# A change to a kernel

A Trainium2 kernel in raw Bass. Each change is traced through the code before it is run; then its result is given, and at the end why.

## The inputs

From the reference program:

~~~python
kernel_name = 'mk_gnn_preln_d2_gnn_r64_59b6d0'
~~~

The reference program's inputs, by name, type and shape:

~~~text
x: float32 [100000, 64]
src: int32 [50000]
dst: int32 [50000]
edge_attr_32: float32 [50000, 32]
L0_gnn_u: float32 [16, 1]
L0_gnn_W1: float32 [97, 128]
L0_gnn_b1: float32 [128]
L0_gnn_W2: float32 [128, 64]
L0_gnn_b2: float32 [64]
L1_gnn_W: float32 [64, 64]
L1_gnn_b: float32 [64]
~~~

## The kernel

This version passes the check below. Parts that the changes do not touch are left out, as marked.

~~~python
from contextlib import ExitStack
import concourse.bass as bass
from concourse import mybir
# ... lines 4 to 9 stand in the diff
ACT = mybir.ActivationFunctionType
AX = mybir.AxisListType
P = 128
N = 100000
E = 50000
FE = 32
D = 64
HID = 128
EPS = 1e-5
COLS = 512
POS = P * COLS
BT = 4
BLK = BT * P
BLOCKS = -(-E // BLK)
PAIRS = BLOCKS // 2
STEP = 1024
UNIT = 128
PER = 8
WP = 112
CONST = (126, 127)
# ... lines 30 to 35 stand in the diff
PAD = GROUPS * UNIT
DUMMY = STEP
ROWS = BLOCKS * STEP + DUMMY
HALF_E = E // 2
# ... lines 40 to 44 left out
XRING = 8
HRING = 2
LEAD = 4
SP_LOADS = (6, 4)
RRING = 4
WRING = 4
ORING = 3
TAIL = 12
SRC_REC, SRC_WIN, SRC_HOT, SRC_EXP, SRC_ADD, SRC_PUT = 1, 3, 5, 6, 7, 9
DST_TAKE, DST_CONV, DST_REC, DST_WIN, DST_HOT, DST_EXP, DST_ADD, DST_PUT = 1, 2, 3, 6, 8, 9, 10, 12
assert BLOCKS % 2 == 0 and N <= BLOCKS * STEP and PAD % STEP == 0
assert HALF_E < 2 ** LOW and LOW_TOP < 255 * 256 and PAD + HIGH_ADD < 2 ** 17
assert BT * REC <= DUMMY // P * D
assert HRING * STEP <= SPAN * GROUPS // 2
def valid(n):
    return 0 <= n < BLOCKS
def build(nc, x, src, dst, edge_attr, u, W1, b1, W2, b2, W, b, out):
# ... lines 62 to 68 stand in the diff
        def ps(name, shape):
            return ctx.enter_context(nc.psum_tensor(name, shape, F32))
        def sem(name):
            return ctx.enter_context(nc.semaphore(name))
        def several(name, k):
            return [sem(f"{name}_{b_}") for b_ in range(k)]
# ... lines 75 to 82 left out
        low_i = sb("low_i", [P, COLS], I32)
        dummy_f = sb("dummy_f", [P, COLS])
        prow_i = sb("prow_i", [P, P], I32)
        flip = sb("flip", [P, 7, P])
        psign_i = sb("psign_i", [P, 1], I32)
# ... lines 88 to 96 stand in the diff
        limit = sb("limit", [1, GROUPS])
        pad_rec = sb("pad_rec", [P, DUMMY // P * D])
# ... lines 99 to 140 left out
        share = sb("share", [P, COLS])
# ... lines 142 to 155 left out
        over2 = sb("over2", [1, GROUPS])
# ... lines 157 to 161 left out
        xa = [sb(f"xa{b_}", [P, BT, D]) for b_ in range(XRING)]
        source_i = sb("source_i", [P, BT], I32)
        stage_i = sb("stage_i", [P, BT], I32)
        c_rows = [sb(f"c_rows{b_}", [96, 2 * BLK]) for b_ in range(2)]
        feats = [sb(f"feats{b_}", [96, BLK]) for b_ in range(2)]
        carry = sb("carry", [96, 1])
        hid = [sb(f"hid{b_}", [P, BLK]) for b_ in range(2)]
# ... lines 169 to 175 stand in the diff
        din = [sb(f"din{b_}", [P, 2, BLK]) for b_ in range(2)]
        dout = [sb(f"dout{b_}", [P, 2, BLK]) for b_ in range(ORING)]
        stat = [sb(f"stat{b_}", [P, BT, 6]) for b_ in range(2)]
        mv = [sb(f"mv{b_}", [P, BT, 2]) for b_ in range(2)]
        sd = [sb(f"sd{b_}", [P, BT]) for b_ in range(2)]
# ... lines 181 to 184 left out
        whole = sb("whole", [P, BT, D])
        gagg = sb("gagg", [D + 1, BLK])
        p_g = [ps(f"p_g{b_}", [P, BLK]) for b_ in range(2)]
        p_z = [ps(f"p_z{b_}", [P, BLK]) for b_ in range(2)]
        p_m = [ps(f"p_m{b_}", [P, BLK]) for b_ in range(2)]
        p_t = ps("p_t", [P, COLS])
        p_u = ps("p_u", [P, COLS])
# ... lines 192 to 198 stand in the diff
        s_v = sem("vector_step")
        s_src = sem("src_loaded")
# ... lines 201 to 210 left out
        s_numbers = sem("numbers_counted")
        s_cast = sem("numbers_cast")
# ... lines 213 to 220 left out
        s_tail = sem("tail_filled")
# ... lines 222 to 227 left out
        s_col = sem("sorted_columns_copied")
# ... lines 229 to 236 left out
        s_preset1 = sem("dst_onehots_preset")
        s_start = sem("src_starts_ready")
        gathered = several("gathered", XRING)
        rows_in = two("rows_in")
        scaled, turned, scanned, feats_ok = sem("scaled"), sem("turned"), sem("scanned"), sem("feats_ok")
        z_ok, hid_ok, m_ok = sem("z_ok"), sem("hid_ok"), sem("m_ok")
# ... lines 243 to 249 stand in the diff
        stat_ok, var_ok, sd_ok, rstd_ok = sem("stat_ok"), sem("var_ok"), sem("sd_ok"), sem("rstd_ok")
        h_ok, ht_ok, hts_ok = sem("h_ok"), sem("ht_ok"), sem("hts_ok")
        g_dense_in, g_dense_ok, g_dense_out = two("g_dense_in"), two("g_dense_ok"), two("g_dense_out")
        g_row_in, g_row_ok, g_sent = two("g_row_in"), two("g_row_ok"), two("g_sent")
# ... lines 254 to 257 left out
        g_agg, g_carry, g_y, g_rec, g_stored = sem("g_agg"), sem("g_carry"), sem("g_y"), sem("g_rec"), sem("g_stored")
# ... lines 259 to 271 left out
        def win_count(k):
            return sum(16 * PER for j in range(k % WRING, k + 1, WRING))
# ... lines 274 to 283 left out
        def rows_of(table, side, k):
            at = table[STEP * 2 * k:STEP * (2 * k + 2), :]
# ... lines 286 to 288 left out
        def looped_rows(table, m):
            return table[bass.ds(STEP * m, STEP), :].rearrange("(q p t) d -> p q (t d)", p=P, t=2)
        def buf_rows(tile, b_=0):
            return tile[:, b_, :].rearrange("p (q r) -> p q r", q=4)
        def pair_rows(tile, side):
            if side == 0:
                return tile[:, :, :]
# ... lines 296 to 302 stand in the diff
            full = HALF_E // COLS
            for h in range(2):
# ... lines 305 to 308 left out
            for to, of in ((0, 0), (1, 2), (2, 1)):
                sp.dma_start(w1_s[FE * to:FE * (to + 1), :], W1[FE * of:FE * (of + 1), :]).then_inc(s_w, 16)
# ... lines 311 to 320 left out
            full = E // COLS
            for t, a in ((dn_i, dst), (ds_i, src)):
                sp.dma_start(t[0:full, :], as_rows(a[0:full * COLS])).then_inc(s_dstl, 16)
                sp.dma_start(t[full:full + 1, 0:E - full * COLS], as_row(a[full * COLS:E])).then_inc(s_dstl, 16)
            sp.dma_start(pair[0:full - 1, :], as_rows(dst[COLS - 1:COLS - 1 + (full - 1) * COLS])[:, 0:2]).then_inc(s_dstl, 16)
# ... lines 326 to 332 stand in the diff
                sp.wait_ge(s_row, nth)
                sp.dma_start(as_rows(rows_src[r]), tile[:, :]).then_inc(s_rw, 16)
# ... lines 335 to 337 left out
            sp.wait_ge(s_rw, 48)
# ... lines 339 to 353 stand in the diff
                if side == 0 and k == PAIRS - 1:
                    sp.dma_start(din[k % 2][:, 0, :], x[STEP * 2 * k:STEP * (2 * k + 1), :].rearrange("(p t) d -> p (t d)", p=P)).then_inc(d_in[side][k % 2], 16)
                    sp.dma_start(din[k % 2][0:(N - STEP * (2 * k + 1)) // 8, 1, :], x[STEP * (2 * k + 1):N, :].rearrange("(p t) d -> p (t d)", t=8)).then_inc(d_in[side][k % 2], 16)
                else:
                    sp.dma_start(pair_rows(din[k % 2], side), rows_of(table, side, k)).then_inc(d_in[side][k % 2], 16)
            def store_dense(side, k, table):
                sp.wait_ge(added, BLOCKS * side + 2 * k + 2)
                sp.dma_start(rows_of(table, side, k), pair_rows(dout[k % ORING], side)).then_inc(d_out[side][k % ORING], 16)
            for k in range(2):
                sp.dma_start(c_rows[k][:, :], rows_src[:, 2 * BLK * k:2 * BLK * (k + 1)].unsqueeze(1).to_broadcast([3, FE, 2 * BLK])).then_inc(rows_in[k], 16)
            for n in range(BLOCKS + SRC_PUT + 2):
                if n == SRC_WIN:
                    sp.wait_ge(s_preset, WRING)
                    sp.wait_ge(s_tail, 64)
                    sp.wait_ge(s_start, 1)
# ... lines 369 to 374 left out
            for b_ in range(ORING):
                sp.wait_ge(d_out[0][b_], 16 * ((PAIRS - 1 - b_) // ORING + 1))
            sp.sem_inc(table_ok, 1)
            sp.wait_ge(s_fast, 1)
            with sp.If(sp.value_load(fast[0:1, 0:1], min_val=0, max_val=1)):
                for m in range(BLOCKS - TAIL, BLOCKS):
                    sp.dma_start(tail_of(m), tail_block(T, m)).then_inc(tail_in, 16)
                def store_tail(m):
                    sp.wait_ge(added, BLOCKS + m + 1)
# ... lines 384 to 393 left out
                for b_ in range(ORING):
                    sp.wait_ge(d_out[1][b_], 16 * ((ringed[1] - 1 - b_) // ORING + 1))
                sp.wait_ge(tail_out, 16 * TAIL)
            with sp.Else():
                def dense(side, table, to):
# ... lines 399 to 410 left out
                        step(n)
# ... lines 412 to 418 stand in the diff
                    sp.wait_ge(rec_out[slot], 16 * ((BLOCKS - 1 - slot) // RRING + 1))
# ... lines 420 to 431 left out
                dense(1, T, out)
# ... lines 433 to 439 stand in the diff
        @block.gpsimd
        def _(pool):
            g = nc.gpsimd
            step = [0]
            def link(ins):
                step[0] += 1
                ins.then_inc(s_pool, 1)
                pool.wait_ge(s_pool, step[0])
# ... lines 448 to 450 left out
            for m in range(7):
                g.iota(flip[:, m, :].bitcast(I32), [[2 ** (6 - m), P]], base=64, channel_multiplier=0).then_inc(s_flip, 1)
# ... lines 453 to 456 left out
            g.iota(base_i[:, :], [[1, GROUPS]], base=0, channel_multiplier=0).then_inc(s_numbers, 1)
# ... lines 458 to 463 stand in the diff
            link(g.memset(one[:, :], 1.0))
            link(g.memset(one_b[:, :], 1.0))
            link(g.memset(wrong[:, :], 0.0))
            link(g.memset(pad_rec[:, :], -1.0))
# ... lines 468 to 473 left out
            g.affine_select(out=ident[:, :], in_=ident[:, :], compare_op=ALU.not_equal, fill=1.0, base=0,
                                 pattern=[[-1, P]], channel_multiplier=1).then_inc(s_const, 1)
# ... lines 476 to 485 left out
            def gather_attr(n):
                behind = n - LEAD
                for t in range(BT):
                    if t == 0 and n >= XRING:
                        pool.wait_ge(turned, n - XRING + 1)
                    if t == 1 and valid(behind):
                        pool.wait_ge(feats_ok, behind + 1)
                    elif t == 2 and valid(behind - SRC_ADD):
                        pool.wait_ge(added, behind - SRC_ADD + 1)
                    elif t == 3 and valid(behind - SRC_HOT):
                        pool.wait_ge(hot_ok, behind - SRC_HOT + 1)
                    g.indirect_dma_start(
                        out=xa[n % XRING][:, t, 0:FE], out_offset=None, in_=edge_attr,
                        in_offset=bass.IndirectOffsetOnAxis(ap=gi[0][:, BT * n + t:BT * n + t + 1], axis=0)).then_inc(gathered[n % XRING], 16)
            def gather_x(n):
                k = BLOCKS + n
                behind = n - LEAD
                if n < XRING:
                    pool.wait_ge(turned, k - XRING + 1)
                for t in range(BT):
                    if t == 0 and valid(behind):
                        pool.wait_ge(var_ok, behind + 1)
                    elif t == 1 and valid(behind - DST_HOT):
                        pool.wait_ge(hot_ok, BLOCKS + behind - DST_HOT + 1)
                    elif t == 2 and valid(behind):
                        pool.wait_ge(h_ok, behind + 1)
                    elif t == 3 and valid(behind - DST_ADD):
                        pool.wait_ge(added, BLOCKS + behind - DST_ADD + 1)
                    g.indirect_dma_start(
                        out=xa[k % XRING][:, t, :], out_offset=None, in_=T,
                        in_offset=bass.IndirectOffsetOnAxis(ap=gi[1][:, BT * n + t:BT * n + t + 1], axis=0)).then_inc(gathered[k % XRING], 16)
# ... lines 517 to 519 left out
            for b_ in range(XRING):
                pool.wait_ge(gathered[b_], 16 * BT * len(range(b_, BLOCKS, XRING)))
            pool.wait_ge(s_base, 2)
            for r, t in enumerate(hot1):
                g.tensor_copy(t[96:P, :, :], ident[96:P, CONST[1]:CONST[1] + 1].unsqueeze(2).to_broadcast([P - 96, PER, UNIT])).then_inc(s_preset1, 1)
                pool.wait_ge(s_preset1, r + 1)
# ... lines 526 to 531 left out
            with pool.Else():
                def scatter(side, table):
                    with g.Fori(0, BLOCKS) as n:
                        pool.wait_ge(g_row_ok[side], n + 1)
                        pool.sem_inc(pool_blocks, 1)
                        for t in range(BT):
                            g.indirect_dma_start(
                                out=table, out_offset=bass.IndirectOffsetOnAxis(ap=stage_i[:, t:t + 1], axis=0),
                                in_=whole[:, t, :], in_offset=None, compute_op=ALU.add).then_inc(g_sent[side], 16)
                    pool.wait_ge(g_sent[side], 16 * BT * BLOCKS)
                scatter(0, T)
                with g.Fori(0, BLOCKS) as n:
                    pool.wait_ge(g_edge, n + 1)
                    pool.sem_inc(pool_blocks, 1)
                    for t in range(BT):
                        g.indirect_dma_start(
                            out=source_i[:, t:t + 1], out_offset=None, in_=src.rearrange("(e a) -> e a", a=1),
                            in_offset=bass.IndirectOffsetOnAxis(ap=stage_i[:, t:t + 1], axis=0)).then_inc(g_source, 16)
                    pool.wait_ge(g_source, 16 * BT * (n + 1))
                    pool.sem_inc(pool_blocks, 1)
                    for t in range(BT):
                        g.indirect_dma_start(
                            out=xa[0][:, t, :], out_offset=None, in_=T,
                            in_offset=bass.IndirectOffsetOnAxis(ap=source_i[:, t:t + 1], axis=0)).then_inc(g_x, 16)
                scatter(1, out)
        @block.scalar
        def _(act):
            s = nc.scalar
            def count_below(plane):
                for k in range(SPAN):
                    last = s.activation(sign_out[:, :], plane[:, :], ACT.Sign, bias=bound[:, k:k + 1], scale=-1.0,
                                        accum_out=signs[:, k:k + 1])
                    last.then_inc(s_signs, 1)
                    signs_n[0] += 1
# ... lines 566 to 572 stand in the diff
            s.copy(dn_f[:, :], dn_i[:, :]).then_inc(s_dcast, 1)
            s.copy(ds_f[:, :], ds_i[:, :]).then_inc(s_dplane, 1)
# ... lines 575 to 577 left out
            act.wait_ge(s_cast, 1)
            for k in range(SPAN):
                s.activation(above[:, k, :], group_of[:, :], ACT.Sign, bias=bound_u[:, k:k + 1], scale=-1.0).then_inc(s_steps, 1)
# ... lines 581 to 589 stand in the diff
                last = s.copy(to[:, :].rearrange("c (n t) -> c t n", t=BT), of[:, :].rearrange("c (t n) -> c t n", n=P))
            last.then_inc(s_dcols, 1)
            act.wait_ge(s_base, 1)
            for h, row in enumerate(p_s[1]):
                last = s.copy(start_f[:, 400 * h:400 * (h + 1)], row[0:1, 0:400])
            last.then_inc(s_near, 1)
            act.wait_ge(s_wts, 1)
            for t in hot0:
                last = s.copy(t[96:P, :, :], ident[96:P, CONST[0]:CONST[0] + 1].unsqueeze(2).to_broadcast([P - 96, PER, UNIT]))
            last.then_inc(s_hot0, 1)
            act.wait_ge(s_hot0, 1)
# ... lines 601 to 644 stand in the diff
            from_columns(gi[0], p_t).then_inc(s_gi, 1)
            act.wait_ge(s_bound, 2)
# ... lines 647 to 666 stand in the diff
                        last = s.copy(start_f[:, 400 * h:400 * (h + 1)], row[0:1, 0:400])
                    last.then_inc(s_near, 1)
                if valid(n - SRC_REC):
                    record(0, n - SRC_REC)
                    store_rec(0, n - SRC_REC)
                if n == SRC_WIN:
                    act.wait_ge(s_tail, 64)
                    act.wait_ge(s_start, 1)
                if valid(n - SRC_WIN):
                    upper_windows(0, n - SRC_WIN)
            def deviation(n):
                act.wait_ge(var_ok, n + 1)
# ... lines 679 to 686 stand in the diff
                for n in range(BLOCKS + DST_WIN):
                    if valid(n):
                        deviation(n)
                    if valid(n - DST_TAKE):
# ... lines 691 to 706 left out
        def _(dve):
            step = [0]
            v = nc.vector
            def link(ins):
                step[0] += 1
                ins.then_inc(s_v, 1)
                dve.wait_ge(s_v, step[0])
# ... lines 714 to 724 left out
            def row_of_empty():
                dve.wait_ge(s_w, 192)
                link(v.scalar_tensor_tensor(bias_z[:, :], w1u[:, :], u_s[:, 0:1], b1_s[:, :], ALU.mult, ALU.add))
                v.tensor_scalar(r0[:, :], bias_z[:, :].to_broadcast([P, P]), 0.0, None, ALU.max).then_inc(s_r0, 1)
# ... lines 729 to 756 left out
            def bounds(first_node_i):
# ... lines 758 to 760 left out
                v.tensor_scalar(bound[:, :], bound_u[:, :], float(UNIT), UNIT / 2 - 0.5, ALU.mult, ALU.add).then_inc(s_bound, 1)
            def rows_above():
                for k in range(SPAN):
                    v.tensor_scalar(above[:, k, :], group_of[:, :], bound_u[:, k:k + 1], None, ALU.is_gt)
                dve.wait_ge(s_signs, SPAN * 2)
                link(v.tensor_scalar(less[:, 1:SPAN + 1], signs[:, :], 0.5, COLS / 2, ALU.mult, ALU.add))
                v.tensor_tensor(in_group[:, :], less[:, 1:SPAN + 1], less[:, 0:SPAN], ALU.subtract).then_inc(s_above, 1)
# ... lines 768 to 775 stand in the diff
                link(v.tensor_scalar(wrong[0:1, 5:6], start_f[:, LAST:LAST + 1], float(E), None, ALU.not_equal))
# ... lines 777 to 784 stand in the diff
                link(v.tensor_scalar(wrong[0:1, 4:5], start_f[:, last:last + 1], float(E), None, ALU.not_equal))
# ... lines 786 to 828 left out
            def sort(to_turn, turned_by, beside=lambda t: None):
# ... lines 830 to 847 left out
                def exchange_halves(d, of=None, half_of=None, last=False, turned_next=False):
# ... lines 849 to 856 left out
                    first, _ = pairs(first_b, d)
                    apart, _ = pairs(apart_b, d)
                    v.tensor_tensor(first, lo, hi, ALU.is_ge)
                    step[0] += 1
                    v.tensor_tensor(apart, hlo, hhi, ALU.subtract).then_inc(s_v, 1)
# ... lines 862 to 901 left out
            def decode(side):
                link(v.tensor_scalar(srcs_i[:, :], sorted_in[:, :].bitcast(I32), 2 ** LOW - 1, None, ALU.bitwise_and))
                link(v.scalar_tensor_tensor(gidx_f[:, :], half_a[:, :], float(HALF_E), srcs_i[:, :], ALU.mult, ALU.add))
                v.tensor_scalar(gidx_f[:, :], gidx_f[:, :], float(E - 1), None, ALU.min).then_inc(s_tt[side], 1)
# ... lines 906 to 915 left out
            def prepare(side, ka, kb):
# ... lines 917 to 919 left out
                v.tensor_tensor(tm[:, 0:1], nodef[:, 0:1], side_in[:, 0:1], ALU.is_equal).then_inc(s_row, 1)
                dve.wait_ge(s_row, 1 + 3 * side)
                if side == 0:
# ... lines 923 to 926 left out
                    v.tensor_scalar(td[:, :], td[:, :], BIG, None, ALU.mult).then_inc(s_row, 1)
# ... lines 928 to 933 left out
                if side == 0:
# ... lines 935 to 940 left out
                    v.tensor_scalar(hb[:, :], ha[:, :], -1.0, 1.0, ALU.mult, ALU.add).then_inc(s_row, 1)
# ... lines 942 to 956 left out
            link(v.tensor_copy(low_node_i[:, 1:2], nodef[:, 0:1]))
# ... lines 958 to 992 stand in the diff
                if pair_ >= ringed[side]:
                    if m == 2 * ringed[side]:
                        dve.wait_ge(tail_in, 16 * TAIL)
                    v.scalar_tensor_tensor(tail_of(m), p_e[side][m % len(p_e[side])][:, :].rearrange("p (s d) -> p s d", d=D), 0.0, tail_of(m),
                                           ALU.max, ALU.add).then_inc(added, 1)
# ... lines 998 to 1003 left out
                if side == 0:
                    ins = v.tensor_tensor(dout[pair_ % ORING][:, b_, :], to[:, :], din[pair_ % 2][:, b_, :], ALU.add)
                else:
                    ins = v.scalar_tensor_tensor(dout[pair_ % ORING][:, b_, :], to[:, :], 0.0, din[pair_ % 2][:, b_, :], ALU.max, ALU.add)
# ... lines 1008 to 1021 stand in the diff
                if n == 1:
# ... lines 1023 to 1026 left out
                if n == 5:
                    dve.wait_ge(s_wsum, 1)
                    v.tensor_scalar(fast[:, :], p_u[0:1, COLS - 1:COLS], 0.0, None, ALU.is_equal).then_inc(s_fast, 1)
# ... lines 1030 to 1032 left out
            with dve.If(dve.value_load(fast[0:1, 0:1], min_val=0, max_val=1)):
                def moments(n):
                    k = BLOCKS + n
                    dve.wait_ge(gathered[k % XRING], 16 * BT * (k // XRING + 1))
# ... lines 1037 to 1041 left out
                        last = v.bn_aggr(mv[n % 2][:, t, :], stat[n % 2][:, t, :])
                    last.then_inc(var_ok, 1)
# ... lines 1044 to 1051 stand in the diff
                                               ALU.subtract, ALU.mult)
                    last.then_inc(h_ok, 1)
# ... lines 1054 to 1061 stand in the diff
                        normalize(n)
                    if valid(n - DST_ADD):
                        add_dense(1, n - DST_ADD)
            with dve.Else():
                step[0] = links
                dve.wait_ge(s_col, 2)
                def dense(side, row):
                    def step(n, parts=1):
                        dve.wait_ge(g_dense_in[side], 16 * (n + parts))
                        v.tensor_tensor(dout[0][:, 0, :].rearrange("p (q d) -> p q d", d=D),
                                        din[0][:, 0, :].rearrange("p (q d) -> p q d", d=D),
                                        row[:, :].unsqueeze(1).to_broadcast([P, 2 * BT, D]), ALU.add).then_inc(g_dense_ok[side], 1)
# ... lines 1074 to 1078 left out
                def stage_rows(side):
                    with v.Fori(0, BLOCKS) as n:
                        dve.wait_ge(g_row_in[side], 16 * (n + 1))
                        v.tensor_copy(whole[:, :, :], rec[0][:, :, 0:D])
                        v.tensor_copy(stage_i[:, :], sx[:, bass.ds(BT * n, BT)]).then_inc(g_row_ok[side], 1)
# ... lines 1084 to 1098 left out
                with v.Fori(0, BLOCKS) as n:
                    v.tensor_copy(stage_i[:, :], gi[1][:, bass.ds(BT * n, BT)]).then_inc(g_edge, 1)
# ... lines 1101 to 1112 left out
                    v.scalar_tensor_tensor(nmr[0][:, :], mv[0][:, :, 0], -1.0, rstd[0][:, :], ALU.mult, ALU.mult).then_inc(g_norm, 1)
# ... lines 1114 to 1116 left out
                    v.tensor_tensor_scan(gagg[0:D, :], c_rows[0][0:D, 0:BLK], p_g[0][0:D, :], carry[0:D, 0:1],
                                         ALU.mult, ALU.add).then_inc(g_agg, 1)
# ... lines 1119 to 1125 stand in the diff
                    v.tensor_copy(rowmax[:, :], eps_t[:, :])
                    dve.wait_ge(g_carry, n + 1)
# ... lines 1128 to 1130 left out
        def _(pe):
# ... lines 1132 to 1183 left out
            turn_columns(p_t, sorted_in)
            turn_columns(p_g[1], spare).then_inc(s_pt[0], 1)
            pe.wait_ge(s_wts, 1)
# ... lines 1187 to 1200 stand in the diff
                pe.wait_ge(hid_ok, n + 1)
                if n >= 1:
                    pe.wait_ge(copied, n)
                mm(p_m[0][:, 0:BT * D], one_b[0:3, :], nc3[0:3, :, :].rearrange("p q d -> p (q d)"), start=True, stop=False)
                for t in range(BT):
                    last = mm(p_m[0][:, D * t:D * (t + 1)], hid[n % 2][:, P * t:P * (t + 1)], w2_s[:, :], start=False, stop=t == BT - 1)
                last.then_inc(m_ok, 1)
            def expand(side, m):
# ... lines 1209 to 1211 left out
                if side == 1 or m >= 2:
                    pe.wait_ge(added, max(k - len(ring) + 1, BLOCKS * side))
                stream(to, BLK)
                pe.wait_ge(hot_ok, k + 1)
                for s in range(PER):
                    last = mm(to[:, D * s:D * (s + 1)], hots[side][m % HRING][:, s, :], win[k % WRING][:, s, 0:D], start=True, stop=True)
                last.then_inc(expanded, 1)
# ... lines 1219 to 1221 left out
            for n in range(BLOCKS + SRC_EXP):
# ... lines 1223 to 1233 left out
                if valid(n):
                    layer1(n)
            pe.wait_ge(s_fast, 1)
# ... lines 1237 to 1244 stand in the diff
                def conv(n):
                    k = BLOCKS + n
                    pe.wait_ge(hts_ok, n + 1)
# ... lines 1248 to 1251 left out
                    last.then_inc(m_ok, 1)
                for n in range(BLOCKS + DST_EXP):
                    if valid(n - DST_EXP):
                        expand(1, n - DST_EXP)
                    if valid(n - DST_EXP) and valid(n - DST_EXP + 1):
                        pe.wait_ge(added, max(BLOCKS + n - DST_EXP + 1 - len(p_e[1]) + 1, BLOCKS))
# ... lines 1258 to 1295 left out
~~~

## The check

Each version is built for the chip and then run in the instruction-level simulator with its race detector on. The run must end, and the outputs must be finite and agree with the reference within bounds. A version can fail by a data race, a semaphore race, a deadlock, NaN or inf, wrong values, a read of memory that it has not written, or a refusal by the build. The simulator fills memory that was never written with NaN and refuses most reads of bytes that still belong to an earlier tile.

## Change 1, to the kernel above

~~~diff
--- before.py
+++ after.py
@@ -4,6 +4,7 @@
 F32 = mybir.dt.float32
 I32 = mybir.dt.int32
 U32 = mybir.dt.uint32
+U8 = mybir.dt.uint8
 BF16 = mybir.dt.bfloat16
 F16 = mybir.dt.float16
 ALU = mybir.AluOpType
@@ -30,6 +31,7 @@
 AHEAD = 1
 REC = 66
 KEY = 64
+ROW = 4 * REC
 GROUPS = 800
 SPAN = 12
 LAST = BLOCKS * PER
@@ -62,7 +64,7 @@
     T = nc.dram_tensor("node_table", [ROWS, D], F32).ap()
     rows_src = nc.dram_tensor("rows_src", [3, POS], F32).ap()
     rows_dst = nc.dram_tensor("rows_dst", [1, POS], F32).ap()
-    recs = [nc.dram_tensor(f"records{s}", [(BLOCKS + 1) * BLK, REC], F32).ap() for s in range(2)]
+    recs = [nc.dram_tensor(f"records{s}", [(BLOCKS + 1) * BLK * ROW], U8).ap() for s in range(2)]
     with ExitStack() as ctx:
         def sb(name, shape, dt=F32):
             return ctx.enter_context(nc.sbuf_tensor(name, shape, dt))
@@ -88,9 +90,9 @@
         psign = sb("psign", [P, 1])
         eps_t = sb("eps_t", [P, 1])
         shifted = sb("shifted", [P, P + 2])
-        node_of = sb("node_of", [P, 2 * UNIT], BF16)
+        node_of_i = sb("node_of_i", [P, STEP], I32)
+        node_of = sb("node_of", [P, STEP])
         base_i = sb("base_i", [P, GROUPS], I32)
-        base_f = sb("base_f", [P, GROUPS])
         group_of = sb("group_of", [P, GROUPS], F16)
         span_f = sb("span_f", [P, SPAN])
         limit_i = sb("limit_i", [1, GROUPS], I32)
@@ -169,7 +171,6 @@
         dn_i, ds_i = hid[0][:, :].bitcast(I32), hid[1][:, :].bitcast(I32)
         rec = [sb(f"rec{b_}", [P, BT, REC]) for b_ in range(RRING)]
         win = [sb(f"win{b_}", [P, 8, REC]) for b_ in range(WRING)]
-        rel = [sb(f"rel{b_}", [P, PER]) for b_ in range(2)]
         hot0 = [sb(f"oneh{b_}", [P, PER, UNIT]) for b_ in range(HRING)]
         hot1 = [shared_f[:, STEP * b_:STEP * (b_ + 1)].rearrange("p (s n) -> p s n", n=UNIT) for b_ in range(HRING)]
         hots = (hot0, hot1)
@@ -192,7 +193,6 @@
         p_e = [[p_t, p_u], [p_t, p_u, p_z[1]]]
         p_d = [[p_m[0]], [p_m[0], p_z[0]]]
         p_s = [(p_t, p_u), p_m]
-        nodes = p_m[1][:, 0:2 * UNIT]
         s_w = sem("weights_loaded")
         s_const = sem("constants_made")
         s_pool = sem("pool_step")
@@ -243,7 +243,7 @@
         copied = sem("records_copied")
         rec_out = several("rec_out", RRING)
         win_in = several("win_in", WRING)
-        rel_ok, hot_ok, expanded, added = sem("rel_ok"), sem("hot_ok"), sem("expanded"), sem("added")
+        hot_ok, expanded, added = sem("hot_ok"), sem("expanded"), sem("added")
         d_in = [two(f"dense_in{s}") for s in range(2)]
         d_out = [several(f"dense_out{s}", ORING) for s in range(2)]
         tail_in, tail_out = sem("tail_rows_in"), sem("tail_rows_out")
@@ -296,7 +296,11 @@
             return tile[:, :, :].rearrange("p b (s d) -> p (b s) d", d=D)
         left = N - (BLOCKS - 1) * STEP - 512
         def rec_rows(side, n):
-            return recs[side][BLK * n:BLK * (n + 1), :].rearrange("(p t) r -> p (t r)", t=BT)
+            return recs[side][BLK * ROW * n:BLK * ROW * (n + 1)].rearrange("(p b) -> p b", b=BT * ROW)
+        def looped_recs(side, n):
+            return recs[side][bass.ds(BLK * ROW * n, BLK * ROW)].rearrange("(p b) -> p b", b=BT * ROW)
+        def window_rows(side, at):
+            return recs[side][bass.ds(at, WP * ROW)].rearrange("(p b) -> p b", b=ROW)
         @block.sync
         def _(sp):
             sp.wait_ge(s_pad, 1)
@@ -326,7 +330,7 @@
             sp.dma_start(pair[full - 1:full, :], as_row(dst[full * COLS - 1:full * COLS + 1])).then_inc(s_dstl, 16)
             sp.wait_ge(s_const, 1)
             for s in range(2):
-                sp.dma_start(recs[s][BLOCKS * BLK:, :].rearrange("(p t) r -> p (t r)", t=BT), pad_rec[:, 0:BT * REC]).then_inc(s_tail, 16)
+                sp.dma_start(rec_rows(s, BLOCKS), pad_rec[:, 0:BT * REC].bitcast(U8)).then_inc(s_tail, 16)
             for t in (T, out):
                 sp.dma_start(t[BLOCKS * STEP:ROWS, :].rearrange("(p c) d -> p (c d)", p=P), pad_rec[:, :]).then_inc(s_tail, 16)
             def store_row(r, tile, nth):
@@ -339,15 +343,15 @@
             def windows(side, m):
                 g = BLOCKS * side + m
                 starts = start_row[side][0:1, PER * m:PER * m + SP_LOADS[side]]
-                _, at = nc.values_load_multi_w_load_instructions(starts, engines=[mybir.EngineType.SP], min_val=0, max_val=E,
+                _, at = nc.values_load_multi_w_load_instructions(starts, engines=[mybir.EngineType.SP], min_val=0, max_val=E * ROW,
                                                                  skip_runtime_bounds_check_because="each start is a count of rows, lowered to its limit on the chip")
                 for n in range(AHEAD + 1) if m == 0 else [min(m + AHEAD, BLOCKS - 1)]:
                     stored = BLOCKS * side + n
                     sp.wait_ge(rec_out[stored % RRING], 16 * (stored // RRING + 1))
-                if g >= WRING:
+                if side == 1:
                     sp.wait_ge(expanded, g - WRING + 1)
                 for q in range(SP_LOADS[side]):
-                    sp.dma_start(win[g % WRING][0:WP, q, :], recs[side][bass.ds(at[q], WP), :]).then_inc(win_in[g % WRING], 16)
+                    sp.dma_start(win[g % WRING][0:WP, q, :].bitcast(U8), window_rows(side, at[q])).then_inc(win_in[g % WRING], 16)
             def load_dense(side, k, table):
                 if k >= 2 or side == 1:
                     sp.wait_ge(added, BLOCKS * side + max(2 * k - 2, 0))
@@ -412,7 +416,7 @@
                     step(BLOCKS - 1)
                 def load_records(side):
                     with nc.sync.Fori(0, BLOCKS) as n:
-                        sp.dma_start(rec[0][:, :, 0:D], recs[side][bass.ds(BLK * n, BLK), 0:D].rearrange("(p t) d -> p t d", t=BT)).then_inc(g_row_in[side], 16)
+                        sp.dma_start(rec[0][:, :, :].rearrange("p t r -> p (t r)").bitcast(U8), looped_recs(side, n)).then_inc(g_row_in[side], 16)
                         sp.wait_ge(g_sent[side], 16 * BT * (n + 1))
                         sp.sem_inc(sp_steps, 1)
                 for slot in range(RRING):
@@ -433,7 +437,7 @@
                 with nc.sync.Fori(0, BLOCKS) as n:
                     sp.dma_start(c_rows[0][0:D, 0:BLK], rows_dst[0, bass.ds(BLK * n, BLK)].partition_broadcast(D)).then_inc(g_c, 16)
                     sp.wait_ge(g_rec, n + 1)
-                    sp.dma_start(recs[1][bass.ds(BLK * n, BLK), 0:D].rearrange("(p t) d -> p t d", t=BT), whole[:, :, :]).then_inc(g_stored, 16)
+                    sp.dma_start(looped_recs(1, n), rec[1][:, :, :].rearrange("p t r -> p (t r)").bitcast(U8)).then_inc(g_stored, 16)
                     sp.wait_ge(g_stored, 16 * (n + 1))
                     sp.sem_inc(sp_steps, 1)
                 load_records(1)
@@ -458,6 +462,8 @@
             pool.wait_ge(s_numbers, 1)
             g.iota(limit_i[:, :], [[BLK, GROUPS // PER], [0, PER]], base=(AHEAD + 1) * BLK - 2 * WP, channel_multiplier=0).then_inc(s_numbers, 1)
             pool.wait_ge(s_numbers, 2)
+            g.iota(node_of_i[:, :], [[1, STEP]], base=0, channel_multiplier=0).then_inc(s_numbers, 1)
+            pool.wait_ge(s_numbers, 3)
             pool.wait_ge(s_keys, 1)
             link(g.tensor_scalar(span_f[:, :], prow_i[:, 0:SPAN], 0.5, None, ALU.add))
             link(g.memset(eps_t[:, :], EPS))
@@ -566,7 +572,7 @@
                     if k < SPAN - 1:
                         act.wait_ge(s_signs, signs_n[0])
             signs_n = [0]
-            act.wait_ge(s_numbers, 2)
+            act.wait_ge(s_numbers, 3)
             s.copy(group_of[:, :], base_i[:, :]).then_inc(s_cast, 1)
             act.wait_ge(s_dpad, 1)
             act.wait_ge(s_dstl, 96)
@@ -581,9 +587,8 @@
             act.wait_ge(s_steps, SPAN)
             for k in range(SPAN):
                 s.activation(above[:, k, :], above[:, k, :], ACT.Relu, scale=-1.0).then_inc(s_steps, 1)
-            s.copy(node_of[:, :], base_i[:, 0:2 * UNIT])
-            s.copy(limit[:, :], limit_i[:, :])
-            s.activation(base_f[:, :], base_i[:, :], ACT.Copy, scale=float(UNIT)).then_inc(s_cast, 1)
+            s.activation(limit[:, :], limit_i[:, :], ACT.Copy, scale=float(ROW))
+            s.copy(node_of[:, :], node_of_i[:, :]).then_inc(s_cast, 1)
             act.wait_ge(s_cast, 2)
             act.wait_ge(s_dturn, 1)
             for to, of in ((gi[1], p_z[0]), (rn[1], p_z[1])):
@@ -601,44 +606,32 @@
             for r, t in enumerate(win):
                 s.copy(t[96:P, :, 0:D], added_rows[96:P, :].unsqueeze(1).to_broadcast([P - 96, PER, D])).then_inc(s_preset, 1)
                 act.wait_ge(s_preset, r + 1)
-            def scale_attr(n):
-                act.wait_ge(gathered[n % XRING], 16 * BT * (n // XRING + 1))
-                for t in range(BT):
-                    last = s.activation(xa[n % XRING][:, t, FE:2 * FE], xa[n % XRING][:, t, 0:FE], ACT.Copy,
-                                        scale=share[:, BT * n + t:BT * n + t + 1])
-                last.then_inc(scaled, 1)
             def upper_windows(side, m):
                 g = BLOCKS * side + m
                 starts = start_row[side][0:1, PER * m + SP_LOADS[side]:PER * (m + 1)]
-                _, at = nc.values_load_multi_w_load_instructions(starts, engines=[mybir.EngineType.Activation], min_val=0, max_val=E,
+                _, at = nc.values_load_multi_w_load_instructions(starts, engines=[mybir.EngineType.Activation], min_val=0, max_val=E * ROW,
                                                                  skip_runtime_bounds_check_because="each start is a count of rows, lowered to its limit on the chip")
                 for n in range(AHEAD + 1) if m == 0 else [min(m + AHEAD, BLOCKS - 1)]:
                     stored = BLOCKS * side + n
                     act.wait_ge(rec_out[stored % RRING], 16 * (stored // RRING + 1))
-                if g >= WRING:
-                    act.wait_ge(expanded, g - WRING + 1)
                 for q in range(PER - SP_LOADS[side]):
-                    s.dma_start(win[g % WRING][0:WP, SP_LOADS[side] + q, :], recs[side][bass.ds(at[q], WP), :]).then_inc(win_in[g % WRING], 16)
+                    s.dma_start(win[g % WRING][0:WP, SP_LOADS[side] + q, :].bitcast(U8), window_rows(side, at[q])).then_inc(win_in[g % WRING], 16)
             def load_rows(k):
                 act.wait_ge(feats_ok, 2 * k - 2)
                 s.dma_start(c_rows[k % 2][:, :], rows_src[:, 2 * BLK * k:2 * BLK * (k + 1)].unsqueeze(1).to_broadcast([3, FE, 2 * BLK])).then_inc(rows_in[k % 2], 16)
             def hidden(n):
                 act.wait_ge(z_ok, n + 1)
-                if n >= 2:
-                    act.wait_ge(m_ok, n - 1)
                 s.activation(hid[n % 2][:, :].rearrange("p (t n) -> p n t", n=P), p_z[n % 2][:, :].rearrange("p (n t) -> p n t", t=BT),
                              ACT.Relu, bias=bias_z[:, :]).then_inc(hid_ok, 1)
             def record(side, n):
                 k = BLOCKS * side + n
                 act.wait_ge(m_ok, k + 1)
-                if k >= RRING:
-                    act.wait_ge(rec_out[k % RRING], 16 * (k // RRING))
                 s.copy(rec[k % RRING][:, :, KEY], rn[side][:, BT * n:BT * (n + 1)])
                 s.copy(rec[k % RRING][:, :, 0:D], delta(k)).then_inc(copied, 1)
             def store_rec(side, n):
                 k = BLOCKS * side + n
                 act.wait_ge(copied, k + 1)
-                s.dma_start(rec_rows(side, n), rec[k % RRING][:, :, :].rearrange("p t r -> p (t r)")).then_inc(rec_out[k % RRING], 16)
+                s.dma_start(rec_rows(side, n), rec[k % RRING][:, :, :].rearrange("p t r -> p (t r)").bitcast(U8)).then_inc(rec_out[k % RRING], 16)
             def from_columns(to, of):
                 return s.copy(to[:, :].rearrange("c (n t) -> c t n", t=BT), of[:, :].rearrange("c (t n) -> c t n", n=P))
             act.wait_ge(s_pt[0], 15)
@@ -647,20 +640,15 @@
             count_below(nodef)
             act.wait_ge(s_pt[0], 19)
             from_columns(share, p_u).then_inc(s_col, 1)
-            act.wait_ge(s_col, 1)
-            scale_attr(0)
             act.wait_ge(s_pt[0], 20)
             from_columns(rn[0], p_g[1])
             from_columns(sx, p_t).then_inc(s_col, 1)
             act.wait_ge(s_col, 2)
-            scale_attr(1)
             for n in range(BLOCKS + SRC_WIN):
                 if valid(n - 1):
                     hidden(n - 1)
                 if n % 2 == 0 and n >= 2 and valid(n + 2):
                     load_rows((n + 2) // 2)
-                if valid(n + 2):
-                    scale_attr(n + 2)
                 if n == 3:
                     act.wait_ge(s_base, 2)
                     for h, row in enumerate(p_s[0]):
@@ -679,8 +667,6 @@
                 s.activation(sd[n % 2][:, :], mv[n % 2][:, :, 1], ACT.Sqrt, bias=eps_t[:, :]).then_inc(sd_ok, 1)
             def take_turned(n):
                 act.wait_ge(ht_ok, n + 1)
-                if n >= 2:
-                    act.wait_ge(m_ok, BLOCKS + n - 1)
                 s.activation(agg[n % 2][:, :], p_g[n % 2][:, 0:2 * P], ACT.Relu).then_inc(hts_ok, 1)
             act.wait_ge(s_fast, 1)
             with act.If(act.value_load(fast[0:1, 0:1], min_val=0, max_val=1)):
@@ -768,8 +754,8 @@
             def dst_group_starts():
                 dve.wait_ge(s_near, 1)
                 dve.wait_ge(s_cast, 2)
-                v.tensor_tensor(start_row[1][:, :], start_f[:, :], limit[:, :], ALU.min)
-                v.tensor_tensor(over2[:, :], start_f[:, :], limit[:, :], ALU.is_gt)
+                v.scalar_tensor_tensor(start_row[1][:, :], start_f[:, :], float(ROW), limit[:, :], ALU.mult, ALU.min)
+                v.scalar_tensor_tensor(over2[:, :], start_f[:, :], float(ROW), limit[:, :], ALU.mult, ALU.is_gt)
                 link(v.tensor_tensor(over[:, 0:LAST], start_f[:, 1:LAST + 1], start_f[:, 0:LAST], ALU.subtract))
                 link(v.scalar_tensor_tensor(over[:, 0:LAST], over[:, 0:LAST], float(WP), over2[:, 0:LAST], ALU.is_gt, ALU.add))
                 link(v.reduce_sum(wrong[0:1, 1:2], over[:, 0:LAST], AX.X))
@@ -777,8 +763,8 @@
             def group_starts():
                 last = LAST
                 dve.wait_ge(s_near, 2)
-                v.tensor_tensor(start_row[0][:, :], start_f[:, :], limit[:, :], ALU.min).then_inc(s_start, 1)
-                link(v.tensor_tensor(over2[:, :], start_f[:, :], limit[:, :], ALU.is_gt))
+                v.scalar_tensor_tensor(start_row[0][:, :], start_f[:, :], float(ROW), limit[:, :], ALU.mult, ALU.min).then_inc(s_start, 1)
+                link(v.scalar_tensor_tensor(over2[:, :], start_f[:, :], float(ROW), limit[:, :], ALU.mult, ALU.is_gt))
                 link(v.tensor_tensor(over[:, 0:last], start_f[:, 1:last + 1], start_f[:, 0:last], ALU.subtract))
                 link(v.scalar_tensor_tensor(over[:, 0:last], over[:, 0:last], float(WP), over2[:, 0:last], ALU.is_gt, ALU.add))
                 v.reduce_sum(wrong[0:1, 0:1], over[:, 0:last], AX.X)
@@ -958,35 +944,34 @@
             bounds(low_node_i[:, 1:2])
             prepare(0, sorted_in, spare)
             link(v.memset(carry[:, :], 0.0))
+            def scale_attr(n):
+                dve.wait_ge(gathered[n % XRING], 16 * BT * (n // XRING + 1))
+                v.tensor_tensor(xa[n % XRING][:, :, FE:2 * FE], xa[n % XRING][:, :, 0:FE],
+                                share[:, BT * n:BT * (n + 1)].unsqueeze(2).to_broadcast([P, BT, FE]), ALU.mult).then_inc(scaled, 1)
             def scans(n):
                 dve.wait_ge(turned, n + 1)
                 if n % 2 == 0:
                     dve.wait_ge(rows_in[n // 2 % 2], 16 * (n // 4 + 1))
                 if n >= 1:
                     dve.wait_ge(feats_ok, n)
-                if n >= 2:
-                    dve.wait_ge(z_ok, n - 1)
                 f, c, at = feats[n % 2], c_rows[n // 2 % 2], BLK * (n % 2)
                 first = carry[:, 0:1] if n == 0 else feats[(n - 1) % 2][:, BLK - 1:BLK]
                 v.tensor_tensor_scan(f[0:64, :], c[0:64, at:at + BLK], p_g[n % 2][0:64, :], first[0:64],
                                      ALU.mult, ALU.add)
                 v.tensor_tensor_scan(f[64:96, :], c[64:96, at:at + BLK], p_g[n % 2][0:32, :], first[64:96],
                                      ALU.min, ALU.max).then_inc(feats_ok, 1)
-            def relative(side, m):
-                k = BLOCKS * side + m
-                dve.wait_ge(win_in[k % WRING], win_count(k))
-                v.tensor_tensor(rel[k % 2][0:WP, :], win[k % WRING][0:WP, :, KEY], base_f[0:WP, PER * m:PER * (m + 1)],
-                                ALU.subtract).then_inc(rel_ok, 1)
             def onehots(side, m):
                 k = BLOCKS * side + m
-                if m >= HRING:
+                if side == 1 and m < HRING:
+                    dve.wait_ge(s_preset1, HRING)
+                elif side == 1:
                     dve.wait_ge(expanded, k - HRING + 1)
-                elif side == 1:
-                    dve.wait_ge(s_preset1, HRING)
-                dve.wait_ge(rel_ok, k + 1)
-                near = rel[k % 2][0:WP, :]
-                v.tensor_tensor(hots[side][m % HRING][0:WP, :, :], nodes[0:WP, 0:UNIT].unsqueeze(1).to_broadcast([WP, PER, UNIT]),
-                                near.unsqueeze(2).to_broadcast([WP, PER, UNIT]), ALU.is_equal).then_inc(hot_ok, 1)
+                elif m == HRING:
+                    dve.wait_ge(expanded, 1)
+                dve.wait_ge(win_in[k % WRING], win_count(k))
+                v.scalar_tensor_tensor(hots[side][m % HRING][0:WP, :, :],
+                                       win[k % WRING][0:WP, :, KEY:KEY + 1].to_broadcast([WP, PER, UNIT]), -float(STEP * m),
+                                       node_of[0:WP, :].rearrange("p (s n) -> p s n", n=UNIT), ALU.add, ALU.is_equal).then_inc(hot_ok, 1)
             def add_dense(side, m):
                 k, pair_, b_ = BLOCKS * side + m, m // 2, m % 2
                 dve.wait_ge(expanded, k + 1)
@@ -1008,14 +993,17 @@
                 ins.then_inc(added, 1)
             dve.wait_ge(s_cast, 2)
             dve.wait_ge(s_near, 1)
-            link(v.tensor_copy(nodes, node_of[:, :]))
+            dve.wait_ge(s_col, 1)
+            scale_attr(0)
+            scale_attr(1)
             for n in range(BLOCKS + SRC_ADD):
                 if valid(n):
                     scans(n)
                 if valid(n - SRC_ADD):
                     add_dense(0, n - SRC_ADD)
+                if valid(n + 2):
+                    scale_attr(n + 2)
                 if valid(n - SRC_HOT):
-                    relative(0, n - SRC_HOT)
                     onehots(0, n - SRC_HOT)
                 if n == 0:
                     dst_group_starts()
@@ -1044,8 +1032,6 @@
                 def normalize(n):
                     dve.wait_ge(sd_ok, n + 1)
                     v.reciprocal(rstd[n % 2][:, :], sd[n % 2][:, :]).then_inc(rstd_ok, 1)
-                    if n >= 2:
-                        dve.wait_ge(ht_ok, n - 1)
                     dve.wait_ge(rstd_ok, n + 1)
                     for t in range(BT):
                         last = v.tensor_scalar(hn[n % 2][:, t, :], xa[(BLOCKS + n) % XRING][:, t, :], mv[n % 2][:, t, 0:1], rstd[n % 2][:, t:t + 1],
@@ -1054,8 +1040,6 @@
                 for n in range(BLOCKS + DST_ADD):
                     if valid(n):
                         moments(n)
-                    if valid(n - DST_HOT):
-                        relative(1, n - DST_HOT)
                     if valid(n - DST_HOT):
                         onehots(1, n - DST_HOT)
                     if valid(n):
@@ -1119,7 +1103,7 @@
                     dve.wait_ge(g_agg, n + 1)
                     v.tensor_copy(carry[0:D, :], gagg[0:D, BLK - 1:BLK]).then_inc(g_carry, 1)
                     dve.wait_ge(g_y, n + 1)
-                    v.scalar_tensor_tensor(whole[:, :, :], p_m[0][:, 0:BT * D].rearrange("p (t d) -> p t d", d=D), 0.0,
+                    v.scalar_tensor_tensor(rec[1][:, :, 0:D], p_m[0][:, 0:BT * D].rearrange("p (t d) -> p t d", d=D), 0.0,
                                            relub[:, :].unsqueeze(1).to_broadcast([P, BT, D]),
                                            ALU.max, ALU.subtract).then_inc(g_rec, 1)
                     dve.wait_ge(g_stored, 16 * (n + 1))
@@ -1187,14 +1171,10 @@
             pe.wait_ge(s_dcols, 1)
             def turn_attr(n):
                 pe.wait_ge(scaled, n + 1)
-                if n >= 2:
-                    pe.wait_ge(feats_ok, n - 1)
                 for t in range(BT):
                     last = tr(p_g[n % 2][0:2 * FE, t::BT], xa[n % XRING][:, t, :], ident[:, :])
                 last.then_inc(turned, 1)
             def layer1(n):
-                if n >= 2:
-                    pe.wait_ge(hid_ok, n - 1)
                 pe.wait_ge(feats_ok, n + 1)
                 mm(p_z[n % 2][:, :], w1_s[:, :], feats[n % 2][:, :], start=True, stop=True).then_inc(z_ok, 1)
             def layer2(n):
@@ -1237,8 +1217,6 @@
             with pe.If(pe.value_load(fast[0:1, 0:1], min_val=0, max_val=1)):
                 def turn_h(n):
                     pe.wait_ge(h_ok, n + 1)
-                    if n >= 2:
-                        pe.wait_ge(hts_ok, n - 1)
                     for h in range(2):
                         last = tr(p_g[n % 2][:, P * h:P * (h + 1)], hn[n % 2][:, 2 * h:2 * h + 2, :].rearrange("p t d -> p (t d)"), ident[:, :])
                     last.then_inc(ht_ok, 1)
~~~

### Trace

1. The hunks, in order.
- `U8`, `ROW = 264`; `recs` become flat byte tensors of 99*512*264 bytes.
- `node_of_i` and `node_of` are [P, 1024]; `base_f`, `rel`, `nodes` and `rel_ok` go.
- `rec_rows`, `looped_recs` and `window_rows` address bytes; the tail store uses `rec_rows(s, BLOCKS)`.
- SP `windows`: limit E*ROW, byte offsets, and the `expanded` wait only for side 1.
- The slow path loads whole records and stores them from `rec[1]`.
- Pool adds an iota; ACT waits `s_numbers` 3, scales `limit`, casts `node_of`.
- `scale_attr` moves from ACT to DVE as one multiply.
- ACT loses the `expanded` wait in `upper_windows`, `m_ok` in `hidden` and `take_turned`, and `rec_out` in `record`.
- The starts are scaled by ROW. `onehots` becomes one `scalar_tensor_tensor`.
- DVE loses `z_ok` and `ht_ok`; PE loses `feats_ok`, `hid_ok` and `hts_ok`.

2. Are byte offsets exact? E*ROW = 50000*264 = 13,200,000. The largest limit is 99*512+800 = 51488, times 264 = 13,592,832. Both are below 2^24, so the fp32 products are exact. A start of 50000 plus WP = 112 gives 50112 rows, inside 50688. Minimum and comparison commute with the scaling. This closes.

3. Does the new one-hot match? Before: key - 128*(8m+s) equals n. Now: key - 1024m equals 128s+n, and `node_of` viewed "(s n)" holds that. `node_of` is cast after `s_numbers` 3 and before `s_cast` 2, for which DVE waits. The immediate -1024m is exact, and all tensor operands start at partition 0 in SBUF. SBUF growth is 8192-512-3200-64 = 4416 bytes; the total cannot be formed from the printed lines.

4. `scale_attr` on DVE: `scaled` n+1 follows `scans(n-2)` on the same queue, since `scale_attr(n+2)` comes after `scans(n)`. The Trainium skill's TensorE page calls the DVE queue strict FIFO. That order lets `turn_attr(n)` reuse `p_g[n%2]` without `feats_ok` n-1. `share` is covered by `s_col` 1. The gathered count 16*4*(n//8+1) is unchanged.

5. `hidden(n)` overwrites `hid[n%2]`, read by `layer2(n-2)`. ACT reaches it in trip n+1, after `record(0, n-1)` in trip n waited `m_ok` n. Closed. `layer1(n)` reuses `p_z[n%2]`; the place of `layer2` in the PE loop lies in left-out lines, but any place before `layer1(n)` with hidden n-2 or later covers it.

6. `record` without `rec_out`: in side 0, `record(0,4)` runs in trip 5 and needs store 0. The wait for stores 0 and 1 came in trip 3 with m=0. In a middle trip n, trip n-1 waited for store n-3, while store n-5 is needed. Side 1 trip 7 records 4 and needs store 98; trip 6 (m=0) waits for stores 98 and 99. Closed.

7. Window ring, side 0, ACT. `upper_windows(0, n-3)` writes `win[m%4][0:WP, 6:8]`. The earlier reader is `expand(0, m-4)`, at PE trip m+2 by SRC_EXP = 6. Does anything order them now that `act.wait_ge(expanded, g - WRING + 1)` is gone? In trip n, `record(0, n-1)` waits `m_ok` n, so `layer2(n-1)` is done. That layer2 needs `hid_ok` n, hence `layer1(n-1)`, the last call of PE trip n-1. It therefore follows `expand(0, n-7)` in trip n-1, which is exactly m-4. The TensorE page says matmuls complete in program order. The middle trips close.

8. The last trips of side 0: `for n in range(BLOCKS + SRC_WIN)` ends at n=100. At n=100, m=97, slot 1, and the earlier user is 93. `record` was last valid at n=98. Its `m_ok` 98 proves only that PE trip 97, with `expand(0,91)`, is over, and most likely part of trip 98. `expand(0,93)` belongs to trip 99. The other wait, `min(m + AHEAD, BLOCKS - 1)` = 97, asks for store 97, which hangs on the same `layer2(97)`. `hidden` and `load_rows` are no longer valid. No ACT wait covers the read of `win[1]` by `expand(0,93)`, unless the unprinted PE lines put `layer2(97)` after it. `onehots(0,93)`, at DVE trip 98, is in the same position.

9. SP side 0 also lost its wait. For m=97 it has store 97 plus whatever `added` waits precede it. `load_dense(0,48)` waits `added` 94, which would cover 93, but its place in the loop is left out. No finding is drawn from SP. In side 1 SP keeps the wait, and side 1 is where ACT needs checking.

10. Side 1, fast path. ACT loads 8-4 = 4 windows per block, and `win_count` needs all 8 DMAs. By `range(BLOCKS + DST_WIN)` the window is m=n-6, with earlier user n-10. By DST_EXP = 10, `expand(1, n-10)` runs in PE trip n. ACT trip n knows `var_ok` n+1, from DVE `moments(n)`, and by the constants turned block n-1 and conv n-3, both PE trip n-1. So PE is known only through `expand(1, n-11)`. DVE's own knowledge is no newer: `onehots(1, n-9)` waited for `expand(1, n-11)`. At n=50 the DMA into slots 4 to 7 of `win[(98+44)%4]` = `win[2]` is not ordered after `expand(1,40)`, whose k=138 also maps to slot 2.

11. The tail of side 1 is wider. `deviation` ends at n=97 and `record(1, n-3)` at n=100. Trips 101, 102 and 103 issue m=95, 96 and 97 with only store waits. Block 97 has k=195, slot 3; block 93 has k=191, slot 3. `onehots(1,93)` is in DVE trip 102 and `expand(1,93)` in PE trip 103. ACT may issue the load right after store 97, which depends on a conv in about PE trip 99. The write can land while block 93 is still unread. The same DMAs raise `win_in[3]`, for which `onehots(1,93)` may still be waiting, so a semaphore race is possible alongside. Lines 691 to 706, holding the side 1 calls, are partly left out; the removed wait was inside the printed function.

12. Remaining removals: `take_turned(n)` overwrites `agg[n%2]`, read by conv n-2. With record n-2 in ACT trip n+1 the calls' order is unprinted, but the preceding trip covers conv n-3 only. `ht_ok` for n comes from PE trip n, which by DST_CONV = 2 may precede conv n-2. This stays open. The slow path stores `rec[1]` whole: columns 0:64 are fresh, and 64 holds an old key. Column 65 has no printed writer, though the fast path already stored it.

13. Weighing: the arithmetic, the new one-hot and the rec ring hold. The window ring on ACT does not. Its only guard against overwriting what PE still reads was removed, and the side effects that replace it end with the last records and lag one block in side 1. The first meeting is the side 0 load of block 97 against block 93, then the side 1 loads. Overwritten memory ranks ahead of the shared-semaphore effect, because the bytes move before the increment. The forecast is an unordered access to `win`; the doubt lies in the unprinted PE and ACT call orders.

Verdict before the run: it fails with a data race (chance of passing: 30 in 100).

### Result

The version failed with a data race.

~~~text
PsumBankConflict: PSUM bank conflict (core 0): Activation READ(p_g1) and the earlier PE WRITE(p_g1) both use PSUM bank 1, partitions 0-31, and nothing orders them: the earlier instruction is PE instruction #122 and engine Activation is only synchronized with PE instructions through #114.
Prior Instruction I-16334 :  PE Matmult out=[dt.float32@p_g1_set+3:[[512, 64], [4, 128]]] in=[dt.float32@ident_set:[[128, 128], [1, 128]], dt.float32@xa1_set+192:[[256, 128], [1, 64]]] start_tensor_calc=True stop_tensor_calc=True is_transpose=True tile_size=(128, 64) tile_position=(0, 0)  update:S[turned]++1
Current Instruction I-7448 : ACT TensorCopy wait:S[pe_turned_0]>=20 out=[dt.float32@rn0_set:[[512, 128], [1, 4], [4, 128]]] in=[dt.float32@p_g1_set:[[512, 128], [1, 512]]] 
~~~

## Trying a fix

ACT's current TensorCopy, `from_columns(rn[0], p_g[1])`, reads p_g1 after `pe_turned_0>=20`. PE #122 reads xa1 at +192 and writes p_g1+3, which is `t == 3` of `turn_attr(1)`. ACT is synchronized only through #114. Before the change, ACT itself ran `scale_attr(1)` after both copies and `act.wait_ge(s_col, 2)`, so `scaled` 2 released PE only then. The move to DVE keeps only `dve.wait_ge(s_col, 1)`, which covers `share` but not the later read of `p_g[1]`. The repair has to order that read before the write of `turn_attr(1)`. The copy into `sx` follows it on ACT and raises `s_col` to 2. A DVE wait beside `scale_attr(1)` restores the old edge and still lets `scale_attr(0)`, whose turn writes `p_g[0]`, start at 1.

~~~diff
--- before.py
+++ after.py
@@ -996,4 +996,5 @@
             dve.wait_ge(s_col, 1)
             scale_attr(0)
+            dve.wait_ge(s_col, 2)
             scale_attr(1)
             for n in range(BLOCKS + SRC_ADD):
~~~

`turn_attr(1)` needs `scaled` 2, which now follows both ACT copies. Their inputs come from `prepare(0, ...)`, earlier on DVE, so a cycle is unlikely, and no storage is added. The larger risk is a race this fault hid: `upper_windows` lost its `expanded` wait, and steps 8, 10 and 11 find late loads with no printed order behind the readers of `win`. The left-out PE and ACT call orders may supply it. Chance of passing: 66 in 100.

The patched version failed with a data race.

~~~text
RaceCondition: Single-core race (core 0)
WRITE(win1) without proper synchronization with prior op READ(win1) which is DVE instruction #961, but this WRITE is only synchronized with DVE instructions through #959. The current op is SDMA packets on HWDGE queue of Activation (qActDynamicHW) engines 0,1,2,3,4,5,6,7,8,9,10,11,12,13,14,15 (#339 on engine 0).
Prior Instruction I-13154 : DVE TensorScalarPtr wait:S[win_in_1]>=3072 out=[dt.float32@oneh1_set:[[1024, 112], [1, 1024]]] in=[dt.float32@win1_set+64:[[528, 112], [66, 8], [0, 128]], -95232, dt.float32@node_of_set:[[1024, 112], [1, 1024]]] op0=AluOpType.add reverse0=False op1=AluOpType.is_equal reverse1=False apply_transpose=False is_tensor_scalar_addr=False is_scalar_tensor_tensor=True is_tensor_tensor_scan=False negate_second_output=False  update:S[hot_ok]++1
[cut]
~~~

### A second try, on top of the first

The run shows the first fault gone: DVE #961 is `onehots(0, 93)`, since -95232 is -1024*93 and 3072 is 128*24. The race it hid is that of step 8. An ACT-queue DMA writes win1 while ACT is ordered only through DVE #959. Block 97 reuses slot 1 at trip 100. `record(0, 97)`, at trip 98, is the last `m_ok` wait, and the store waits add nothing after it. The removed `act.wait_ge(expanded, g - WRING + 1)` asked for `expanded` 94, which also follows the one-hot through `hot_ok`. It returns for both sides, since side 1 ends with loads behind store waits only (step 11). SP's side 0 wait has the same gap unless left-out `added` waits fill it, so it returns too. `take_turned` likewise needs conv n-2 finished before it rewrites `agg`, which no printed order gives.

~~~diff
--- before.py
+++ after.py
@@ -349,5 +349,5 @@
                     stored = BLOCKS * side + n
                     sp.wait_ge(rec_out[stored % RRING], 16 * (stored // RRING + 1))
-                if side == 1:
+                if g >= WRING:
                     sp.wait_ge(expanded, g - WRING + 1)
                 for q in range(SP_LOADS[side]):
@@ -615,4 +615,6 @@
                     stored = BLOCKS * side + n
                     act.wait_ge(rec_out[stored % RRING], 16 * (stored // RRING + 1))
+                if g >= WRING:
+                    act.wait_ge(expanded, g - WRING + 1)
                 for q in range(PER - SP_LOADS[side]):
                     s.dma_start(win[g % WRING][0:WP, SP_LOADS[side] + q, :].bitcast(U8), window_rows(side, at[q])).then_inc(win_in[g % WRING], 16)
@@ -668,4 +670,6 @@
             def take_turned(n):
                 act.wait_ge(ht_ok, n + 1)
+                if n >= 2:
+                    act.wait_ge(m_ok, BLOCKS + n - 1)
                 s.activation(agg[n % 2][:, :], p_g[n % 2][:, 0:2 * P], ACT.Relu).then_inc(hts_ok, 1)
             act.wait_ge(s_fast, 1)
~~~

Every window load now follows the matmuls and one-hots of the block four earlier, so neither `win` nor its semaphore is reused early. `take_turned` again follows conv n-2. All three waits stood in the passing kernel with the same counts, and no call moved later on PE, so a deadlock is unlikely. The other removed waits on side 1 follow from `deviation` and `take_turned` on ACT. What remains is a left-out order that one of them relied on, or a byte view that fails later. Chance of passing: 86 in 100.

The patched version passed the check.

The run confirms that the patched version is free of both reported races; it was not run on a chip. The `s_col` 2 wait on DVE also holds back `scans(0)`; a wait on PE before `turn_attr(1)` writes `p_g[1]` would do too. The ACT wait cures ACT's loads into `win`, though the earlier side 0 trips already had that order. SP's side 0 wait, ACT's on side 1 and `take_turned`'s rest on left-out lines, were tested together, and take back part of the change. The first forecast counts step 10 among the "late loads with no printed order"; that step's example is n=50, and it misreads `DST_EXP`, which is 9. The second try's "The other removed waits on side 1 follow from `deviation` and `take_turned` on ACT" is too wide: the `rec_out` wait removed from `record` follows from the store waits in `upper_windows`, as step 6 found.

## Why change 1 failed

The rule for the first fault comes from the PSUM page of the Trainium skill: a PE write and a ScalarE read of one bank and quadrant must be ordered. The page reports `PSUM_COLLISION` and wrong read data there, and the transposes could also replace the columns meant for `rn[0]`. A chip is exposed when the two overlap, or when the transposes land before the copy has read the bank (not run). ACT's program order before `scale_attr(1)` protected these lines.

The second rule is that a reused window buffer may be written only after its last reader. A wait on some later work proves this only while that work is still issued. The removed `expanded` wait held through the last trips; `record` ends earlier.

The trace in hindsight. The forecast of a data race on `win` named a fault that was there, but not the one met first. Step 8 holds: the second run reported its missing order for block 97 against `onehots(0,93)`. Step 4 missed the first fault: it checked `share` against `s_col` 1 and reuse of `p_g` for n of 2 or more, never the earlier ACT read of `p_g[1]` against `turn_attr(1)`. So step 13's "The first meeting is the side 0 load of block 97" is wrong.

Step 11: "`onehots(1,93)` is in DVE trip 102"; 93 + 8 is 101, and `expand(1,93)` is in PE trip 93 + 9 = 102, not 103. Step 10: "By DST_EXP = 10"; the printed constant is 9 (10 is `DST_ADD`), so `expand(1, n-10)` is in PE trip n-1, where the printed loop puts it first. The conv n-3 of that trip, if it follows as step 10 assumes, covers it. So "is not ordered after `expand(1,40)`" and step 13's "lag one block in side 1" do not follow.

Whether the tail of step 11 or SP's loads in step 9 raced was not shown by any run: the last patch put those waits back together. Steps 5, 8, 9, 11 and 12 leaned on left-out call order.

To carry over. When work that raises a semaphore moves to another engine, list every buffer whose earlier reads or writes the old engine had finished before that increment, including one-time setup reads of PSUM banks, and test the first trip on each bank separately from the steady loop. When a wait is dropped because another one implies it, test the last trips too, where the other one may no longer be issued.
